# A change to a kernel

A Trainium2 kernel in raw Bass. Each change is traced through the code before it is run; then its result is given, and at the end why.

## The inputs

From the reference program:

~~~python
kernel_name = 'mk_conv_preact_d1_conv_nchw64_bc1bca'
_drawn_inputs = setup_inputs
def setup_inputs(seed: int = 0):
    np.random.seed(seed)
    _w = jnp.asarray
    def _rec_inputs():
        import jax
        import jax.numpy as jnp
        _gk = jax.random.key(seed)
        x = -7.109e-05 + 0.9999 * jax.random.normal(jax.random.fold_in(_gk, 1), (16, 64, 256, 256), jnp.float32)
        return x
    x = _rec_inputs()
    def _L0_conv_setup():
        import jax, jax.numpy as jnp
        import numpy as np
        EPS = 1e-08
        QMAX = 127.0
        def _act_quant(x):
            xc = jnp.clip(x, -8.0, 8.0)
            s = jnp.maximum(jnp.max(jnp.abs(jax.lax.stop_gradient(xc))), EPS) / QMAX
            x_int = jnp.clip(jnp.round(xc / s), -QMAX, QMAX)
            return xc + jax.lax.stop_gradient(x_int * s - xc)
        def _weight_quant(w):
            s = jnp.maximum(jnp.mean(jnp.abs(w), axis=(1, 2, 3), keepdims=True), EPS)
            w_q = jnp.clip(jnp.round(w / s), -1.0, 1.0)
            return w + jax.lax.stop_gradient(w_q * s - w)
        key = jax.random.key(seed)
        k1, k2 = jax.random.split(key)
        x = jax.random.normal(k1, (16, 64, 256, 256), dtype=jnp.float32)
        w = jax.random.normal(k2, (64, 64, 1, 1), dtype=jnp.float32) * np.sqrt(2.0 / 64.0)
        return {'x': x, 'weight': w}
    _L0_conv_all = _L0_conv_setup()
    _L0_conv_in = {k: v for k, v in _L0_conv_all.items() if k in ('weight', )}
    del _L0_conv_all
    return {
        "x": x,
        "L0_conv_weight": _L0_conv_in["weight"],
    }
def setup_inputs(seed=0):
    import zlib
    import numpy as np
    out = dict(_drawn_inputs(seed))
    spreads = {}
    factors = {}
    for name, (base, spread) in spreads.items():
        noise = np.random.default_rng([zlib.crc32(name.encode()), seed]).standard_normal(out[name].shape)
        drawn = base * np.exp(spread * noise) if base else spread * noise
        out[name] = jnp.asarray(drawn.astype(out[name].dtype))
    for name, factor in factors.items():
        out[name] = (out[name] * factor).astype(out[name].dtype)
    return out
~~~

## The kernel

This version passes the check below. Lines that stand in the diff are not repeated here, as marked.

~~~python
from contextlib import ExitStack
import concourse.bass as bass
from concourse import mybir
ALU = mybir.AluOpType
ACT = mybir.ActivationFunctionType
AX_X = mybir.AxisListType.X
F32 = mybir.dt.float32
BF16 = mybir.dt.bfloat16
I16 = mybir.dt.int16
P = 128
COLS = 4096
HALF = COLS // 2
KEPT = 5
RING1 = 7
RING2 = 8
SLOTS = RING1 + KEPT
TURN = 2 * RING1
PRE = 8
BANK = 512
GROUPS_NORM = 32
GN_EPS = 1e-5
QUANT_EPS = 1e-8
QMAX = 127.0
CLIP = 8.0
PIECES = 3
FOLD = PIECES * BANK
PLAIN = COLS - 2 * FOLD
def preact_quant_conv_kernel(nc: bass.Bass, x: bass.AP, weight: bass.AP, out: bass.AP):
    B, C, H, W = x.shape
    PIX = H * W
    CO = weight.shape[0]
    assert CO == C and 2 * C == P
    group_size = C // GROUPS_NORM * PIX
    TILES = B
    TC = C * PIX // (P * COLS)
    CHUNKS = TILES * TC
    N1 = CHUNKS - TC
    REST = TC - KEPT
    USES = REST + N1
# ... lines 40 to 45 stand in the diff
    BLOCK2 = BLOCK1 // TC
    OWN = P // TC
    assert GC == 4 and BLOCK1 == 32 and BLOCK2 == 4 and OWN == GC * BLOCK2
    assert PRE + TURNS * TURN == N1 and TURNS * KEPT_PART == KEPT * COLS and KEPT_PART % BANK == 0
    assert TC < EARLY <= 2 * TC and TC == RING2 and REST <= RING1
    flat = x.rearrange("b c h w -> (b c h w)")
    x_chunks = flat.rearrange("(k p f) -> k p f", p=P, f=COLS)
    x_rows = flat.rearrange("(t p c f) -> t c p f", p=P, c=TC, f=COLS)
    out_rows = out.rearrange("b c h w -> (b c h w)").rearrange("(t p c f) -> t c p f", p=P, c=TC, f=COLS)
    w_rows = weight.rearrange("o i a b -> o (i a b)")
    with ExitStack() as ctx:
        def sb(name, shape, dt=F32):
            return ctx.enter_context(nc.sbuf_tensor(name, shape, dt))
        def sem(name):
            return ctx.enter_context(nc.semaphore(name))
        ring = sb("ring", [P, SLOTS, COLS])
        halves = ring[:, :, :].rearrange("p s (h f) -> p (s h) f", h=2)
        kept_parts = ring[:, RING1:SLOTS, :].rearrange("p s f -> p (s f)").rearrange("p (t e) -> p t e", e=KEPT_PART)
        levels = sb("levels", [P, 2, HALF], I16)
        ints = levels[:, :, :].bitcast(BF16)
        shared = levels[:, :, :].rearrange("p h f -> p (h f)").bitcast(F32)
        folded = [shared[:, n * BANK:(n + 1) * BANK] for n in range(PIECES)]
        first_sums = sb("first_sums", [P, TC])
# ... lines 69 to 80 stand in the diff
        out_scale = sb("out_scale", [P, 1])
        w_small = sb("w_small", [P, 4])
        w_lhsT = sb("w_lhsT", [P, P], BF16)
        ident = sb("ident", [P, P])
# ... lines 85 to 91 stand in the diff
            taken[0] += cols
            assert taken[0] <= HALF
            return shared[:, taken[0] - cols:taken[0]]
        w_dup = small(C)
        w_below = small(C)
        w_half = small(C // 2).bitcast(BF16)
        w_tern = small(P // 2).bitcast(BF16)
        ident_bf = small(P // 2).bitcast(BF16)
        in_block1 = small(P // BLOCK1)
# ... lines 101 to 110 stand in the diff
        first_mean_ps = banks[:, 2, 0:1]
        w_ps = banks[:, 3, 0:P]
        pair_junk = product[:, 1, :]
# ... lines 114 to 121 stand in the diff
        masks_ready = sem("masks_ready")
        ident_ready = sem("ident_ready")
        matrices_ready = sem("matrices_ready")
        w_tern_ready = sem("w_tern_ready")
        w_transposed = sem("w_transposed")
        w_lhsT_ready = sem("w_lhsT_ready")
        kept_loaded = [sem(f"kept_loaded{c}") for c in range(KEPT)]
        first_summed = sem("first_summed")
        first_mean_made = sem("first_mean_made")
        first_mean_kept = sem("first_mean_kept")
        kept_squared = sem("kept_squared")
        first_merged = sem("first_merged")
        grouped = [sem(f"grouped{s}") for s in range(RING1)]
        x_folded = sem("x_folded")
        piece_summed = sem("piece_summed")
        part_made = sem("part_made")
        mean_kept = sem("mean_kept")
# ... lines 139 to 153 stand in the diff
        scaled = sem("scaled")
        clip_done = sem("clip_done")
        multiplied = sem("multiplied")
        combined = sem("combined")
        kept_stored = [sem(f"kept_stored{c}") for c in range(KEPT)]
        stored = [sem(f"stored{s}") for s in range(SLOTS)]
        def slot1(i):
            return (i + SHIFT) % RING1
        def loads1(i, t):
            first = [k for k in range(RING1) if slot1(k) == slot1(i)][0]
            return t * (16 * TURN // RING1) + 16 * ((i - first) // RING1 + 1)
        def slot2(t, c):
            if isinstance(t, int) and t * TC + c < EARLY:
# ... lines 167 to 172 stand in the diff
            return t + ((c - EARLY) // RING2 + 2)
        block = ctx.enter_context(nc.Block())
        @block.sync
        def _(sp):
            for c in range(KEPT):
                sp.dma_start(ring[:, RING1 + c, :], x_rows[0, c]).then_inc(kept_loaded[c], 16)
            for i in range(REST):
                sp.dma_start(ring[:, slot1(i), :], x_rows[0, KEPT + i]).then_inc(grouped[slot1(i)], 16)
            def load1(g, t):
                i = REST + g
                if i >= RING1:
                    sp.wait_ge(maxed, t * TURN + (i - RING1 + 1))
                sp.dma_start(ring[:, slot1(i), :], x_chunks[t * TURN + (TC + g)]).then_inc(grouped[slot1(i)], 16)
            for g in range(PRE):
                load1(g, 0)
            with sp.Fori(0, TURNS) as t:
                for g in range(PRE, PRE + TURN):
                    load1(g, t)
            def load2(t, c):
                s = slot2(t, c)
                m = t * TC + c
# ... lines 194 to 200 stand in the diff
            for c in range(KEPT, TC):
                load2(0, c)
            for c in range(TC):
                load2(1, c)
            with sp.Fori(2, TILES) as t:
# ... lines 206 to 212 stand in the diff
        @block.gpsimd
        def _(pool):
            pool.memset(own_chunk[:, :], 1.0).then_inc(filled, 1)
            pool.memset(in_block1, 1.0).then_inc(filled, 1)
            pool.memset(in_block2, 1.0).then_inc(filled, 1)
# ... lines 218 to 224 stand in the diff
            tables = [(own_chunk[:, :], OWN), (in_block1, BLOCK1), (in_block2, BLOCK2)]
            for table, width in tables:
                pool.affine_select(out=table, in_=table, compare_op=ALU.is_ge, fill=0.0, base=0,
                                   pattern=[[-width, P // width]], channel_multiplier=1).then_inc(masked, 1)
            pool.wait_ge(masked, 3)
            for table, width in tables:
                pool.affine_select(out=table, in_=table, compare_op=ALU.is_ge, fill=0.0, base=width - 1,
                                   pattern=[[width, P // width]], channel_multiplier=-1).then_inc(masks_ready, 1)
            def fold(g, t):
                i = REST + g
                chunk = ring[:, slot1(i), :]
                pool.wait_ge(grouped[slot1(i)], loads1(i, t))
                for n in range(PIECES):
                    if isinstance(t, int) and t == 0 and g == 0:
                        pool.wait_ge(first_summed, 1)
                    elif n + 1 < PIECES:
                        pool.wait_ge(piece_summed, t * (TURN * (PIECES - 1)) + ((g - 1) * (PIECES - 1) + n + 1))
                    else:
                        pool.wait_ge(part_made, t * TURN + g)
                    a = PLAIN + n * BANK
                    pool.tensor_tensor(folded[n], chunk[:, a:a + BANK], chunk[:, a + FOLD:a + FOLD + BANK],
                                       ALU.add).then_inc(x_folded, 1)
            for g in range(PRE):
                fold(g, 0)
            with pool.Fori(0, TURNS) as t:
                for g in range(PRE, PRE + TURN):
                    fold(g, t)
        @block.scalar
        def _(act):
            for h in range(2):
                act.dma_start(w_dup[h:P:2, :], w_rows).then_inc(w_loaded, 16)
            def close(g, t):
# ... lines 257 to 327 stand in the diff
            store(TILES - 1, TC - 1)
        @block.vector
        def _(dve):
            steps = [0]
            def then(instruction):
# ... lines 333 to 339 stand in the diff
                                    .broadcast_to([P, TC, GC, BLOCK2]),
                                    1.0, None, ALU.mult).then_inc(matrices_ready, 1)
            then(nc.vector.tensor_reduce(parity, ident[:, :].rearrange("p (i h) -> p h i", h=2), AX_X, ALU.add))
            dve.wait_ge(masks_ready, 3)
            for m, table, width in ((neg_mean1, in_block1, BLOCK1), (neg_mean2, in_block2, BLOCK2)):
                nc.vector.tensor_scalar(m[:, :].rearrange("p (q e) -> p q e", e=width),
                                        table.rearrange("p (q e) -> p q e", e=1).broadcast_to([P, P // width, width]),
                                        -1.0 / group_size, None, ALU.mult).then_inc(matrices_ready, 1)
            dve.wait_ge(w_loaded, 32)
            then(nc.vector.tensor_reduce(w_small[:, 0:1], w_dup, AX_X, ALU.add, apply_absolute_value=True))
            then(nc.vector.tensor_scalar(w_small[:, 1:2], w_small[:, 0:1], 1.0 / C, QUANT_EPS, ALU.mult, ALU.max))
            then(nc.vector.tensor_scalar(w_small[:, 2:3], w_small[:, 1:2], 0.5, None, ALU.mult))
            then(nc.vector.tensor_scalar(w_small[:, 3:4], w_small[:, 1:2], -0.5, None, ALU.mult))
            then(nc.vector.tensor_scalar(w_below, w_dup, w_small[:, 3:4], None, ALU.is_lt))
            then(nc.vector.scalar_tensor_tensor(w_half, w_dup, w_small[:, 2:3], w_below, ALU.is_gt, ALU.subtract))
            nc.vector.tensor_tensor(w_tern.rearrange("p (i h) -> p i h", h=2),
                                    w_half.rearrange("p (i h) -> p i h", h=1).broadcast_to([P, C, 2]),
                                    parity.rearrange("p (i h) -> p i h", i=1).broadcast_to([P, C, 2]),
                                    ALU.mult).then_inc(w_tern_ready, 1)
            dve.wait_ge(w_transposed, 1)
            nc.vector.tensor_copy(w_lhsT[:, :], w_ps).then_inc(w_lhsT_ready, 1)
            for c in range(TC):
                if c < KEPT:
                    s = RING1 + c
                    dve.wait_ge(kept_loaded[c], 16)
                else:
                    s = slot1(c - KEPT)
                    dve.wait_ge(grouped[s], loads1(c - KEPT, 0))
                then(nc.vector.scalar_tensor_tensor(pair_junk, halves[:, 2 * s, :], 0.0, halves[:, 2 * s + 1, :],
# ... lines 369 to 469 stand in the diff
                i = REST + g
                if not (isinstance(t, int) and t == 0 and g < 2):
                    pe.wait_ge(mean_kept, t * TURN + (g - 1))
                pe.wait_ge(grouped[slot1(i)], loads1(i, t))
                for n in range(PLAIN // BANK):
                    pe.matmul(parts_ps[g % 2], neg_mean1[:, :], ring[:, slot1(i), n * BANK:(n + 1) * BANK],
                              start=(n == 0), stop=False)
                for n in range(PIECES):
                    pe.wait_ge(x_folded, t * (TURN * PIECES) + (g * PIECES + n + 1))
                    pe.matmul(parts_ps[g % 2], neg_mean1[:, :], folded[n], start=False,
                              stop=(n + 1 == PIECES)).then_inc(piece_summed if n + 1 < PIECES else part_made, 1)
            pe.wait_ge(first_summed, 1)
# ... lines 482 to 514 stand in the diff
_OUTS = [((16, 64, 256, 256), 'float32')]
def kernel(**inputs):
    import numpy as _np
    import concourse.bacc as _bacc
    from concourse import mybir as _mybir
    from concourse.bass_utils import run_bass_kernel_spmd as _run
    nc = _bacc.Bacc("TRN2", target_bir_lowering=False, num_devices=1)
    arrays, args = {}, []
    for name in _INS:
        a = _np.ascontiguousarray(inputs[name])
        arrays[f"in_{name}_dram"] = a
        args.append(nc.dram_tensor(f"in_{name}_dram", a.shape, _mybir.dt.from_np(a.dtype), kind="ExternalInput").ap())
    for i, (shape, dtype) in enumerate(_OUTS):
        dt = _mybir.dt.from_np(_np.dtype(dtype))
        args.append(nc.dram_tensor(f"out_{i}_dram", shape, dt, kind="ExternalOutput").ap())
    preact_quant_conv_kernel(nc, *args)
    r = _run(nc, [arrays], core_ids=[0])
    return r.results[0]["out_0_dram"]
~~~

## The check

Each version is built for the chip and then run in the instruction-level simulator with its race detector on. The run must end, and the outputs must be finite and agree with the reference within bounds. A version can fail by a data race, a semaphore race, a deadlock, NaN or inf, wrong values, a read of memory that it has not written, or a refusal by the build. The simulator fills memory that was never written with NaN and refuses most reads of bytes that still belong to an earlier tile. The race detector takes semaphore waits and drains, with what follows from them, as order. Queue order serves between TensorE's matmuls and transposes, except in the row-tile case below; on another engine it does not order a compute instruction's write after an earlier compute instruction's read, whatever the distance. It also counts as data races, when nothing orders them, two engines on one PSUM bank and 32-partition quadrant, reads included; two matmuls from different row tiles of one tiling mode into one bank and quadrant; and two Pool instructions in which different Q7 cores both read or both write the same 16 partitions, the cores being counted from each operand's start partition. A wait on an engine's compute instruction covers its earlier compute instructions. Most reads of SBUF or PSUM bytes last written under another tensor's name are refused, padding included.

## Change 1, to the kernel above

~~~diff
--- before.py
+++ after.py
@@ -40,6 +40,9 @@
     TURNS = (N1 - PRE) // TURN
     SHIFT = (-(USES - RING1)) % RING1
     KEPT_PART = KEPT * COLS // TURNS
+    SOON = N1 + 1 - TURN
+    EXTRA = 2
+    HALVED = 2
     EARLY = min(SLOTS + KEPT, 2 * TC - 1)
     GC = P // (group_size // COLS)
     BLOCK1 = P // GC
@@ -69,12 +72,16 @@
         first_sum = sb("first_sum", [P, 1])
         first_sq_sums = sb("first_sq_sums", [P, REST + TURNS])
         first_sq_maxs = sb("first_sq_maxs", [P, REST + TURNS])
+        tail_sum = sb("tail_sum", [P, 1])
+        tail_max = sb("tail_max", [P, 1])
+        eps = sb("eps", [P, 1])
         group_stats = sb("group_stats", [P, 2, N1 + 1])
         square_sums = sb("square_sums", [P, N1 + 1])
         square_maxs = sb("square_maxs", [P, N1 + 1])
         largest = sb("largest", [P, 1])
-        peak = sb("peak", [1, 2])
+        largest_so_far = sb("largest_so_far", [P, 2])
         amax = sb("amax", [P, 8])
+        by_row = sb("by_row", [P, 2, TILES - 1, TC])
         row_stats = sb("row_stats", [P, 2, TILES])
         act_affine = sb("act_affine", [P, 2, TILES])
         tile_affine = sb("tile_affine", [P, 2, 2, 1])
@@ -85,7 +92,6 @@
         neg_mean1 = sb("neg_mean1", [P, P])
         neg_mean2 = sb("neg_mean2", [P, P])
         pick = sb("pick", [P, P])
-        ones_row = sb("ones_row", [1, P])
         own_chunk = sb("own_chunk", [P, TC])
         taken = [0]
         def small(cols):
@@ -101,10 +107,10 @@
         in_block2 = small(P // BLOCK2)
         heads1 = small(P // BLOCK1)
         parity = small(2)
+        taken[0] = FOLD
         var_eps = small(N1 + 1)
         std = small(N1 + 1)
         work = small(2 * (N1 + 1)).rearrange("p (s n) -> p s n", s=2)
-        by_row = small(2 * N1).rearrange("p (s t k) -> p s t k", s=2, k=TC)
         product = ctx.enter_context(nc.psum_tensor("product", [P, 2, HALF], F32))
         banks = product[:, :, :].rearrange("p h (b n) -> p (h b) n", n=BANK)
         parts_ps = [banks[:, b, :] for b in range(2)]
@@ -114,8 +120,7 @@
         kept_squares = product[:, :, :].rearrange("p h f -> p (h f)")[:, 2 * HALF - KEPT_PART:2 * HALF]
         var_ps = banks[:, 2, 0:N1 + 1]
         picked_ps = banks[:, 3, 0:2 * (N1 + 1)]
-        row_ps = banks[0:1, 0, 0:P]
-        peak_ps = banks[:, 1, 0:1]
+        row_ps = banks[:, 0, 0:P]
         w_loaded = sem("w_loaded")
         filled = sem("filled")
         masked = sem("masked")
@@ -139,15 +144,15 @@
         squared = sem("squared")
         maxed = sem("maxed")
         var_made = sem("var_made")
-        var_kept = sem("var_kept")
         std_guess = sem("std_guess")
         rows_maxed = sem("rows_maxed")
         row_turned = sem("row_turned")
         picked = sem("picked")
         peak_kept = sem("peak_kept")
-        peak_spread = sem("peak_spread")
         amax_guess = sem("amax_guess")
+        stats_ready = sem("stats_ready")
         quant_ready = sem("quant_ready")
+        affine_ready = sem("affine_ready")
         vec_step = sem("vec_step")
         loaded = [sem(f"loaded{s}") for s in range(SLOTS)]
         tile_affine_set = sem("tile_affine_set")
@@ -167,6 +172,8 @@
                 m = t * TC + c
                 return RING1 + m if m < KEPT else m - KEPT
             return (c - EARLY + 2 * TC) % RING2
+        def at_quarter(q):
+            return slice(q % 2 * (HALF // 2), (q % 2 + 1) * (HALF // 2))
         def uses2(t, c):
             if isinstance(t, int) and t * TC + c < EARLY:
                 return 1
@@ -194,7 +201,7 @@
                 if isinstance(t, int) and m < SLOTS:
                     sp.wait_ge(maxed, USES - SLOTS + m + 1)
                 elif isinstance(t, int) and m < EARLY:
-                    sp.wait_ge(kept_stored[m - SLOTS], 16)
+                    sp.wait_ge(kept_stored[m - SLOTS], 32 if m - SLOTS < HALVED else 16)
                 else:
                     sp.wait_ge(stored[s], 16 * (uses2(t, c) - 1))
                 sp.dma_start(ring[:, s, :], x_rows[t, c]).then_inc(loaded[s], 16)
@@ -206,7 +213,7 @@
                 for c in range(TC):
                     load2(t, c)
             for c in range(KEPT):
-                sp.wait_ge(kept_stored[c], 16)
+                sp.wait_ge(kept_stored[c], 32 if c < HALVED else 16)
             for s in range(RING1 + EARLY - SLOTS):
                 last = max(m for m in range(KEPT, CHUNKS) if slot2(m // TC, m % TC) == s)
                 sp.wait_ge(stored[s], 16 * uses2(last // TC, last % TC))
@@ -218,7 +225,8 @@
             pool.memset(heads1, 0.0).then_inc(filled, 1)
             pool.memset(ident[:, :], 0.0).then_inc(filled, 1)
             pool.memset(ident_bf, 0.0).then_inc(filled, 1)
-            pool.wait_ge(filled, 6)
+            pool.memset(eps[:, :], GN_EPS).then_inc(filled, 1)
+            pool.wait_ge(filled, 7)
             for m, width, n in ((ident[:, :], 1, P), (ident_bf, 1, P), (heads1, BLOCK1, P // BLOCK1)):
                 pool.affine_select(out=m, in_=m, compare_op=ALU.not_equal, fill=1.0, base=0,
                                    pattern=[[-width, n]], channel_multiplier=1).then_inc(ident_ready, 1)
@@ -257,71 +265,110 @@
                 k = t * TURN + g
                 act.wait_ge(part_made, k + 1)
                 nc.scalar.activation(parts_ps[g % 2], parts_ps[g % 2], ACT.Copy,
-                                     accum_out=group_stats[:, 0, bass.ds(k, 1)]).then_inc(mean_kept, 1)
+                                     accum_out=group_stats[:, 0, bass.ds(k + 1, 1)]).then_inc(mean_kept, 1)
             def squares(g, t):
                 k = t * TURN + g
                 chunk = ring[:, slot1(REST + g), :]
                 act.wait_ge(mean_kept, k + 1)
-                nc.scalar.activation(chunk, chunk, ACT.Square, bias=group_stats[:, 0, bass.ds(k, 1)],
-                                     accum_out=square_sums[:, bass.ds(k, 1)]).then_inc(squared, 1)
+                nc.scalar.activation(chunk, chunk, ACT.Square, bias=group_stats[:, 0, bass.ds(k + 1, 1)],
+                                     accum_out=square_sums[:, bass.ds(k + 1, 1)]).then_inc(squared, 1)
+            def squares_of_last():
+                act.wait_ge(mean_kept, N1)
+                for h, total in ((0, square_sums[:, N1:N1 + 1]), (1, tail_sum[:, :])):
+                    part = halves[:, 2 * slot1(USES - 1) + h, :]
+                    nc.scalar.activation(part, part, ACT.Square, bias=group_stats[:, 0, N1:N1 + 1],
+                                         accum_out=total).then_inc(squared, 1)
             def squares_of_rest(i):
                 chunk = ring[:, slot1(i), :]
                 act.wait_ge(first_mean_kept, 1)
-                nc.scalar.activation(chunk, chunk, ACT.Square, bias=group_stats[:, 0, N1:N1 + 1],
+                nc.scalar.activation(chunk, chunk, ACT.Square, bias=group_stats[:, 0, 0:1],
                                      accum_out=first_sq_sums[:, i:i + 1]).then_inc(squared, 1)
-            def squares_of_kept(t):
-                nc.scalar.activation(kept_squares, kept_parts[:, bass.ds(t, 1), :], ACT.Square,
-                                     bias=group_stats[:, 0, N1:N1 + 1],
-                                     accum_out=first_sq_sums[:, bass.ds(t + REST, 1)]).then_inc(kept_squared, 1)
-            def turn(t, last=False):
-                for g in range(PRE, PRE + TURN):
-                    if not (last and g + 1 == PRE + TURN):
-                        close(g + 1, t)
-                    squares(g, t)
-                    if g == PRE + 1:
-                        squares_of_kept(t)
+            def squares_of_kept(j):
+                nc.scalar.activation(kept_squares, kept_parts[:, bass.ds(j, 1), :], ACT.Square,
+                                     bias=group_stats[:, 0, 0:1],
+                                     accum_out=first_sq_sums[:, bass.ds(j + REST, 1)]).then_inc(kept_squared, 1)
+            def roots(n, first, cols):
+                act.wait_ge(var_made, n)
+                nc.scalar.activation(std[:, first:first + cols], var_ps[:, first:first + cols], ACT.Sqrt,
+                                     scale=-1.0, bias=eps[:, :]).then_inc(std_guess, 1)
+            act.wait_ge(filled, 7)
+            nc.scalar.activation(amax[:, 7:8], eps[:, :], ACT.Sqrt)
             for i in range(REST):
                 squares_of_rest(i)
             close(0, 0)
             for g in range(PRE):
                 close(g + 1, 0)
                 squares(g, 0)
+                if g == 1:
+                    squares_of_kept(0)
             with act.Fori(0, TURNS - 1) as t:
-                turn(t)
-            turn(TURNS - 1, last=True)
-            act.wait_ge(var_kept, 1)
-            nc.scalar.activation(std, var_eps, ACT.Sqrt).then_inc(std_guess, 1)
-            act.wait_ge(peak_spread, 1)
-            nc.scalar.activation(amax[:, 0:1], peak_ps, ACT.Sqrt).then_inc(amax_guess, 1)
+                for g in range(PRE, PRE + TURN):
+                    close(g + 1, t)
+                    squares(g, t)
+                    if g == PRE + 1:
+                        squares_of_kept(t + 1)
+            for g in range(PRE, PRE + TURN - 2):
+                close(g + 1, TURNS - 1)
+                squares(g, TURNS - 1)
+                if g == PRE + 4:
+                    roots(1, 0, SOON)
+            squares(PRE + TURN - 2, TURNS - 1)
+            close(PRE + TURN - 1, TURNS - 1)
+            squares_of_last()
+            roots(2, SOON, TURN)
+            act.wait_ge(peak_kept, 1)
+            nc.scalar.activation(amax[:, 1:2], amax[:, 0:1], ACT.Sqrt).then_inc(amax_guess, 1)
             act.wait_ge(quant_ready, 1)
             def store(t, c):
                 s = slot2(t, c)
                 done = kept_stored[c] if isinstance(t, int) and t == 0 and c < KEPT else stored[s]
-                act.wait_ge(combined, t * (2 * TC) + 2 * (c + 1))
+                act.wait_ge(combined, EXTRA + t * (2 * TC) + 2 * (c + 1))
                 act.dma_start(out_rows[t, c], ring[:, s, :]).then_inc(done, 16)
+            def store_half(c, h):
+                act.wait_ge(combined, 2 * (h + 1) if c == 0 else EXTRA + 2 * c + (h + 1))
+                act.dma_start(out_rows[0, c][:, h * HALF:(h + 1) * HALF],
+                              halves[:, 2 * slot2(0, c) + h, :]).then_inc(kept_stored[c], 16)
+            act.wait_ge(kept_loaded[0], 16)
+            for q in range(4):
+                nc.scalar.activation(levels[:, q // 2, at_quarter(q)], halves[:, 2 * slot2(0, 0) + q // 2, at_quarter(q)],
+                                     ACT.Identity, bias=act_affine[:, 1, 0:1],
+                                     scale=act_affine[:, 0, 0:1]).then_inc(scaled, 1)
+            store_half(0, 0)
+            for c in range(1, TC):
+                s = slot2(0, c)
+                if c < KEPT:
+                    act.wait_ge(kept_loaded[c], 16)
+                else:
+                    act.wait_ge(loaded[s], 16)
+                for h in range(2):
+                    act.wait_ge(multiplied, EXTRA + (2 * c + h - 1))
+                    nc.scalar.activation(levels[:, h, :], halves[:, 2 * s + h, :], ACT.Identity,
+                                         bias=act_affine[:, 1, 0:1], scale=act_affine[:, 0, 0:1]).then_inc(scaled, 1)
+                    if c == 1:
+                        store_half(h, 1 - h)
+                    elif c == 2 and h == 0:
+                        store_half(1, 1)
+                if c > 2:
+                    store(0, c - 1)
+            act.wait_ge(affine_ready, 1)
             def row_tile(t):
                 for c in range(TC):
                     a = c // (TC // 2)
                     if c % (TC // 2) == 0:
                         nc.scalar.activation(tile_affine[:, a, :, :], act_affine[:, :, bass.ds(t, 1)],
                                              ACT.Copy).then_inc(tile_affine_set, 1)
-                        act.wait_ge(tile_affine_set, t * 2 + (a + 1))
+                        act.wait_ge(tile_affine_set, t * 2 + (a - 1))
                     s = slot2(t, c)
-                    if isinstance(t, int) and t == 0 and c < KEPT:
-                        act.wait_ge(kept_loaded[c], 16)
-                    else:
-                        act.wait_ge(loaded[s], 16 * uses2(t, c))
+                    act.wait_ge(loaded[s], 16 * uses2(t, c))
                     for h in range(2):
-                        if not (isinstance(t, int) and t == 0 and c == 0):
-                            act.wait_ge(multiplied, t * (2 * TC) + (2 * c + h - 1))
+                        act.wait_ge(multiplied, t * (2 * TC) + (EXTRA + 2 * c + h - 1))
                         nc.scalar.activation(levels[:, h, :], halves[:, 2 * s + h, :], ACT.Identity,
                                              bias=tile_affine[:, a, 1, :],
                                              scale=tile_affine[:, a, 0, :]).then_inc(scaled, 1)
                     if c > 0:
                         store(t, c - 1)
-                    elif not (isinstance(t, int) and t == 0):
+                    else:
                         store(t - 1, TC - 1)
-            row_tile(0)
             row_tile(1)
             with act.Fori(2, TILES) as t:
                 row_tile(t)
@@ -333,7 +380,6 @@
                 steps[0] += 1
                 instruction.then_inc(vec_step, 1)
                 dve.wait_ge(vec_step, steps[0])
-            nc.vector.memset(ones_row[:, :], 1.0).then_inc(matrices_ready, 1)
             dve.wait_ge(ident_ready, 3)
             nc.vector.tensor_scalar(pick[:, :].rearrange("p (k j e) -> p k j e", k=TC, j=GC),
                                     heads1.rearrange("p (k j e) -> p k j e", k=1, e=1)
@@ -369,101 +415,130 @@
                                                     ALU.add, ALU.add, accum_out=first_sums[:, c:c + 1]))
             nc.vector.tensor_reduce(first_sum[:, :], first_sums[:, :], AX_X, ALU.add).then_inc(first_summed, 1)
             dve.wait_ge(first_mean_made, 1)
-            nc.vector.tensor_copy(group_stats[:, 0, N1:N1 + 1], first_mean_ps).then_inc(first_mean_kept, 1)
+            nc.vector.tensor_copy(group_stats[:, 0, 0:1], first_mean_ps).then_inc(first_mean_kept, 1)
             def maxima(g, t):
                 k = t * TURN + g
                 dve.wait_ge(squared, k + (REST + 1))
-                nc.vector.tensor_reduce(square_maxs[:, bass.ds(k, 1)], ring[:, slot1(REST + g), :], AX_X,
+                nc.vector.tensor_reduce(square_maxs[:, bass.ds(k + 1, 1)], ring[:, slot1(REST + g), :], AX_X,
                                         ALU.max).then_inc(maxed, 1)
             def maxima_of_rest(i):
                 dve.wait_ge(squared, i + 1)
                 nc.vector.tensor_reduce(first_sq_maxs[:, i:i + 1], ring[:, slot1(i), :], AX_X,
                                         ALU.max).then_inc(maxed, 1)
-            def maxima_of_kept(t):
-                dve.wait_ge(kept_squared, t + 1)
-                return nc.vector.tensor_reduce(first_sq_maxs[:, bass.ds(t + REST, 1)], kept_squares, AX_X, ALU.max)
-            def merge_first():
-                nc.vector.tensor_reduce(square_sums[:, N1:N1 + 1], first_sq_sums[:, :], AX_X,
-                                        ALU.add).then_inc(first_merged, 1)
-                then(nc.vector.tensor_reduce(square_maxs[:, N1:N1 + 1], first_sq_maxs[:, :], AX_X, ALU.max))
-            def turn(t, last=False):
-                for g in range(PRE, PRE + TURN):
-                    if last and g + 1 == PRE + TURN:
-                        dve.wait_ge(var_made, 1)
-                        nc.vector.tensor_scalar(var_eps, var_ps, -1.0, GN_EPS,
-                                                ALU.mult, ALU.add).then_inc(var_kept, 1)
-                    maxima(g, t)
-                    if g == PRE + 1:
-                        if last:
-                            then(maxima_of_kept(t))
-                            merge_first()
-                        else:
-                            maxima_of_kept(t)
+            def maxima_of_kept(j):
+                dve.wait_ge(kept_squared, j + 1)
+                return nc.vector.tensor_reduce(first_sq_maxs[:, bass.ds(j + REST, 1)], kept_squares, AX_X, ALU.max)
+            half_rstd = group_stats[:, 1, :]
+            rstd_square = work[:, 1, :]
+            def statistics(n, first, cols):
+                at = slice(first, first + cols)
+                dve.wait_ge(var_made, n)
+                nc.vector.tensor_scalar(var_eps[:, at], var_ps[:, at], -1.0, GN_EPS, ALU.mult, ALU.add)
+                dve.wait_ge(std_guess, n)
+                then(nc.vector.reciprocal(work[:, 0, at], std[:, at]))
+                then(nc.vector.tensor_tensor(work[:, 1, at], work[:, 0, at], var_eps[:, at], ALU.mult))
+                then(nc.vector.tensor_tensor(work[:, 0, at], work[:, 1, at], std[:, at], ALU.add))
+                then(nc.vector.reciprocal(half_rstd[:, at], work[:, 0, at]))
+                nc.vector.tensor_tensor(rstd_square[:, at], half_rstd[:, at], half_rstd[:, at],
+                                        ALU.mult).then_inc(stats_ready, 1)
+                dve.wait_ge(stats_ready, n)
+            def largest_of(n, first, cols):
+                at = slice(first, first + cols)
+                then(nc.vector.tensor_tensor(work[:, 0, at], square_maxs[:, at], rstd_square[:, at], ALU.mult))
+                then(nc.vector.tensor_reduce(largest_so_far[:, n:n + 1], work[:, 0, at], AX_X, ALU.max))
             for i in range(REST):
                 maxima_of_rest(i)
             for g in range(PRE):
                 maxima(g, 0)
+                if g == 1:
+                    maxima_of_kept(0)
             with dve.Fori(0, TURNS - 1) as t:
-                turn(t)
-            turn(TURNS - 1, last=True)
-            half_rstd = group_stats[:, 1, :]
-            dve.wait_ge(std_guess, 1)
-            then(nc.vector.reciprocal(work[:, 0, :], std))
-            then(nc.vector.tensor_tensor(work[:, 1, :], work[:, 0, :], var_eps, ALU.mult))
-            then(nc.vector.tensor_tensor(work[:, 0, :], work[:, 1, :], std, ALU.add))
-            then(nc.vector.reciprocal(half_rstd, work[:, 0, :]))
+                for g in range(PRE, PRE + TURN):
+                    maxima(g, t)
+                    if g == PRE + 1:
+                        maxima_of_kept(t + 1)
+            for g in range(PRE, PRE + TURN - 1):
+                maxima(g, TURNS - 1)
+                if g == PRE:
+                    nc.vector.tensor_reduce(square_sums[:, 0:1], first_sq_sums[:, :], AX_X,
+                                            ALU.add).then_inc(first_merged, 1)
+                    then(nc.vector.tensor_reduce(square_maxs[:, 0:1], first_sq_maxs[:, :], AX_X, ALU.max))
+                elif g == PRE + 6:
+                    statistics(1, 0, SOON)
+                    largest_of(0, 0, SOON)
+            last_slot = slot1(USES - 1)
+            dve.wait_ge(squared, USES)
+            then(nc.vector.tensor_reduce(square_maxs[:, N1:N1 + 1], halves[:, 2 * last_slot, :], AX_X, ALU.max))
+            dve.wait_ge(squared, USES + 1)
+            statistics(2, SOON, TURN)
+            largest_of(1, SOON, TURN)
+            then(nc.vector.tensor_reduce(largest_so_far[:, 0:1], largest_so_far[:, :], AX_X, ALU.max))
+            nc.vector.tensor_reduce(tail_max[:, :], halves[:, 2 * last_slot + 1, :], AX_X, ALU.max).then_inc(maxed, 1)
             dve.wait_ge(maxed, USES)
-            then(nc.vector.tensor_tensor(work[:, 0, :], square_maxs[:, :], half_rstd, ALU.mult))
-            then(nc.vector.tensor_tensor(work[:, 1, :], work[:, 0, :], half_rstd, ALU.mult))
-            nc.vector.tensor_reduce(largest[:, :], work[:, 1, :], AX_X, ALU.max).then_inc(rows_maxed, 1)
-            dve.wait_ge(row_turned, 1)
-            then(nc.vector.tensor_reduce(peak[:, 0:1], row_ps, AX_X, ALU.max))
-            then(nc.vector.tensor_scalar(peak[:, 0:1], peak[:, 0:1], 4.0, CLIP * CLIP, ALU.mult, ALU.min))
-            nc.vector.tensor_scalar(peak[:, 1:2], peak[:, 0:1], QUANT_EPS * QUANT_EPS, None,
-                                    ALU.max).then_inc(peak_kept, 1)
+            nc.vector.scalar_tensor_tensor(largest[:, :], tail_max[:, :], rstd_square[:, N1:N1 + 1],
+                                           largest_so_far[:, 0:1], ALU.mult, ALU.max).then_inc(rows_maxed, 1)
             own = own_chunk[:, :].rearrange("p (t k) -> p t k", t=1).broadcast_to([P, TILES - 1, TC])
             dve.wait_ge(picked, 1)
-            for i in range(2):
-                at = picked_ps[:, i * (N1 + 1):i * (N1 + 1) + N1].rearrange("p (t k) -> p t k", k=TC)
-                then(nc.vector.tensor_tensor(by_row[:, i, :, :], at, own, ALU.mult))
-            then(nc.vector.tensor_reduce(row_stats[:, :, 1:TILES], by_row, AX_X, ALU.add))
-            then(nc.vector.tensor_copy(row_stats[:, :, 0:1], group_stats[:, :, N1:N1 + 1]))
+            def own_rows(i):
+                at = picked_ps[:, i * (N1 + 1) + 1:(i + 1) * (N1 + 1)].rearrange("p (t k) -> p t k", k=TC)
+                return nc.vector.tensor_tensor(by_row[:, i, :, :], at, own, ALU.mult)
+            own_rows(0)
+            dve.wait_ge(row_turned, 1)
+            then(nc.vector.tensor_reduce(amax[:, 2:3], row_ps, AX_X, ALU.max))
+            nc.vector.tensor_scalar(amax[:, 0:1], amax[:, 2:3], 0.25 * CLIP * CLIP, 0.25 * QUANT_EPS * QUANT_EPS,
+                                    ALU.min, ALU.max).then_inc(peak_kept, 1)
+            then(own_rows(1))
+            dve.wait_ge(peak_kept, 1)
             dve.wait_ge(amax_guess, 1)
-            then(nc.vector.reciprocal(amax[:, 1:2], amax[:, 0:1]))
-            then(nc.vector.tensor_tensor(amax[:, 2:3], amax[:, 1:2], peak_ps, ALU.mult))
-            then(nc.vector.tensor_tensor(amax[:, 3:4], amax[:, 2:3], amax[:, 0:1], ALU.add))
-            then(nc.vector.reciprocal(amax[:, 4:5], amax[:, 3:4]))
-            then(nc.vector.tensor_scalar(amax[:, 5:6], amax[:, 4:5], 4.0 * QMAX, None, ALU.mult))
-            then(nc.vector.tensor_scalar(act_affine[:, 0, :], row_stats[:, 1, :], amax[:, 5:6], None, ALU.mult))
-            then(nc.vector.tensor_tensor(act_affine[:, 1, :], act_affine[:, 0, :], row_stats[:, 0, :], ALU.mult))
-            nc.vector.tensor_scalar(out_scale[:, :], amax[:, 3:4], 0.5 / QMAX, w_small[:, 1:2],
-                                    ALU.mult, ALU.mult).then_inc(quant_ready, 1)
-            dve.wait_ge(quant_ready, 1)
-            def quantise(h, u):
+            then(nc.vector.reciprocal(amax[:, 3:4], amax[:, 1:2]))
+            then(nc.vector.scalar_tensor_tensor(amax[:, 4:5], amax[:, 3:4], amax[:, 0:1], amax[:, 1:2],
+                                                ALU.mult, ALU.add))
+            then(nc.vector.reciprocal(amax[:, 5:6], amax[:, 4:5]))
+            then(nc.vector.tensor_scalar(act_affine[:, 0, 0:1], half_rstd[:, 0:1], amax[:, 5:6], 2.0 * QMAX,
+                                         ALU.mult, ALU.mult))
+            nc.vector.tensor_tensor(act_affine[:, 1, 0:1], act_affine[:, 0, 0:1], group_stats[:, 0, 0:1],
+                                    ALU.mult).then_inc(quant_ready, 1)
+            then(nc.vector.tensor_scalar(out_scale[:, :], amax[:, 4:5], 1.0 / QMAX, w_small[:, 1:2],
+                                         ALU.mult, ALU.mult))
+            def affine_of_rest():
+                then(nc.vector.tensor_reduce(row_stats[:, :, 1:TILES], by_row[:, :, :, :], AX_X, ALU.add))
+                then(nc.vector.tensor_scalar(act_affine[:, 0, 1:TILES], row_stats[:, 1, 1:TILES], amax[:, 5:6], 2.0 * QMAX,
+                                             ALU.mult, ALU.mult))
+                nc.vector.tensor_tensor(act_affine[:, 1, 1:TILES], act_affine[:, 0, 1:TILES], row_stats[:, 0, 1:TILES],
+                                        ALU.mult).then_inc(affine_ready, 1)
+            def quantise(h, u, at=slice(0, HALF)):
                 dve.wait_ge(scaled, u + 1)
-                nc.vector.tensor_scalar(ints[:, h, :], levels[:, h, :], QMAX, -QMAX,
+                nc.vector.tensor_scalar(ints[:, h, at], levels[:, h, at], QMAX, -QMAX,
                                         ALU.min, ALU.max).then_inc(clip_done, 1)
-            def combine(s, h, u):
+            def combine(s, h, u, at=slice(0, HALF)):
                 dve.wait_ge(multiplied, u + 1)
-                part = halves[:, 2 * s + h, :]
-                nc.vector.scalar_tensor_tensor(part, product[:, h, :], out_scale[:, :], part,
+                part = halves[:, 2 * s + h, at]
+                nc.vector.scalar_tensor_tensor(part, product[:, h, at], out_scale[:, :], part,
                                                ALU.mult, ALU.add).then_inc(combined, 1)
-            quantise(0, 0)
-            def row_tile(t, last=False):
-                for c in range(TC):
+            quantise(0, 0, at_quarter(0))
+            for q in range(4):
+                if q < 3:
+                    quantise((q + 1) // 2, q + 1, at_quarter(q + 1))
+                else:
+                    quantise(0, 4)
+                combine(slot2(0, 0), q // 2, q, at_quarter(q))
+            def row_tile(t, first=0, last=False):
+                for c in range(first, TC):
                     for h in range(2):
-                        u = t * (2 * TC) + (2 * c + h)
+                        u = t * (2 * TC) + (EXTRA + 2 * c + h)
                         if not (last and c + 1 == TC and h == 1):
                             quantise(1 - h, u + 1)
                         combine(slot2(t, c), h, u)
-            row_tile(0)
+                    if isinstance(t, int) and t == 0 and c == 3:
+                        affine_of_rest()
+            row_tile(0, first=1)
             row_tile(1)
             with dve.Fori(2, TILES - 1) as t:
                 row_tile(t)
             row_tile(TILES - 1, last=True)
         @block.tensor
         def _(pe):
-            pe.wait_ge(matrices_ready, 4)
+            pe.wait_ge(matrices_ready, 3)
             pe.wait_ge(w_tern_ready, 1)
             pe.matmul(w_ps, w_tern, ident_bf, start=True, stop=True).then_inc(w_transposed, 1)
             def part(g, t):
@@ -482,33 +557,42 @@
             pe.matmul(first_mean_ps, neg_mean2[:, :], first_sum[:, :], start=True, stop=True).then_inc(first_mean_made, 1)
             for g in range(PRE):
                 part(g, 0)
-            with pe.Fori(0, TURNS) as t:
+            with pe.Fori(0, TURNS - 1) as t:
                 for g in range(PRE, PRE + TURN):
                     part(g, t)
-            pe.wait_ge(first_merged, 1)
-            pe.matmul(var_ps[:, N1:N1 + 1], neg_mean2[:, :], square_sums[:, N1:N1 + 1], start=True, stop=True)
-            pe.wait_ge(squared, USES)
-            pe.matmul(var_ps[:, 0:N1], neg_mean1[:, :], square_sums[:, 0:N1], start=True, stop=True).then_inc(var_made, 1)
-            pe.wait_ge(rows_maxed, 1)
-            pe.matmul(row_ps, largest[:, :], ident[:, :], start=True, stop=True).then_inc(row_turned, 1)
+            for g in range(PRE, PRE + TURN):
+                part(g, TURNS - 1)
+                if g == PRE + 3:
+                    pe.wait_ge(first_merged, 1)
+                    pe.matmul(var_ps[:, 0:1], neg_mean2[:, :], square_sums[:, 0:1], start=True, stop=True)
+                    pe.wait_ge(squared, REST + SOON - 1)
+                    pe.matmul(var_ps[:, 1:SOON], neg_mean1[:, :], square_sums[:, 1:SOON],
+                              start=True, stop=True).then_inc(var_made, 1)
+            pe.wait_ge(squared, USES + 1)
+            pe.matmul(var_ps[:, SOON:N1 + 1], neg_mean1[:, :], square_sums[:, SOON:N1 + 1], start=True, stop=False)
+            pe.matmul(var_ps[:, N1:N1 + 1], neg_mean1[:, :], tail_sum[:, :], start=False, stop=True).then_inc(var_made, 1)
+            pe.wait_ge(stats_ready, 2)
             pe.matmul(picked_ps, pick[:, :], group_stats[:, :, :].rearrange("p s n -> p (s n)"),
                       start=True, stop=True).then_inc(picked, 1)
-            pe.wait_ge(peak_kept, 1)
-            pe.matmul(peak_ps, ones_row[:, :], peak[:, 1:2], start=True, stop=True).then_inc(peak_spread, 1)
+            pe.wait_ge(rows_maxed, 1)
+            pe.matmul(row_ps, largest[:, :].broadcast_to([P, P]), ident[:, :], start=True, stop=True).then_inc(row_turned, 1)
             pe.wait_ge(w_lhsT_ready, 1)
-            pe.wait_ge(quant_ready, 1)
-            def row_tile(t):
-                for c in range(TC):
+            def unit(u, h, first, cols, used):
+                pe.wait_ge(clip_done, u + 1)
+                if used is not None:
+                    pe.wait_ge(combined, used)
+                for n in range(first, first + cols):
+                    mm = pe.matmul(product[:, h, n * BANK:(n + 1) * BANK], w_lhsT[:, :],
+                                   ints[:, h, n * BANK:(n + 1) * BANK], start=True, stop=True)
+                mm.then_inc(multiplied, 1)
+            for q in range(4):
+                unit(q, q // 2, q % 2 * 2, 2, None)
+            def row_tile(t, first=0):
+                for c in range(first, TC):
                     for h in range(2):
-                        u = t * (2 * TC) + (2 * c + h)
-                        pe.wait_ge(clip_done, u + 1)
-                        if not (isinstance(t, int) and t == 0 and c == 0):
-                            pe.wait_ge(combined, u - 1)
-                        for n in range(HALF // BANK):
-                            mm = pe.matmul(product[:, h, n * BANK:(n + 1) * BANK], w_lhsT[:, :],
-                                           ints[:, h, n * BANK:(n + 1) * BANK], start=True, stop=True)
-                        mm.then_inc(multiplied, 1)
-            row_tile(0)
+                        u = t * (2 * TC) + (EXTRA + 2 * c + h)
+                        unit(u, h, 0, HALF // BANK, u - 1)
+            row_tile(0, first=1)
             with pe.Fori(1, TILES) as t:
                 row_tile(t)
 _INS = ['x', 'L0_conv_weight']
~~~

### Trace

1. Hunks in order.
 - Constants: SOON, EXTRA, HALVED.
 - SBUF: tail_sum, tail_max, eps, largest_so_far and by_row come in; peak and ones_row go.
 - `taken[0] = FOLD` moves var_eps, std and work inside `shared`.
 - PSUM: row_ps becomes 128 partitions of bank 0; peak_ps goes.
 - Semaphores: var_kept and peak_spread go; stats_ready and affine_ready come.
 - sync: kept_stored thresholds become 32 for c < 2.
 - gpsimd: eps memset, `filled` 7.
 - scalar: statistics columns shift by one, the last chunk is squared in halves, Sqrt reads var_ps directly in two rounds (`roots`), tile 0 starts in quarters.
 - vector: `statistics` and `largest_of` in two rounds, new amax chain, quarters.
 - tensor: the variance matmuls split in two rounds, row_ps by a broadcast largest, `unit`.

2. Constants. TC = 8, TILES = 16, N1 = 120, REST = 3, USES = 123, TURN = 14, PRE = 8, TURNS = 8, SOON = 107, KEPT_PART = 2560, FOLD = 1536. In the last turn t = 7, g = PRE means k = 106 and g = PRE + 13 means k = 119. `PRE + TURNS * TURN` = 120 still holds.

3. Space. ring takes 196608 bytes and levels 8192, together 204800. The other printed tensors come to about 5700 bytes, by_row's 960 included, so about 210500 against about 212800 usable. Per-tensor padding of at most 31 bytes on some thirty names stays inside that. In `shared`, 1536 + 121 + 121 + 242 = 2020, at most 2048.

4. Does the new place of var_eps, std and work meet live data? `folded` covers columns 0 to 1535, so the early round does not touch it. Columns 1536 to 2019 are part of levels half 1, which ACT writes only after `act.wait_ge(quant_ready, 1)`. That increment comes after every DVE use of work, and a wait covers earlier instructions. by_row, read later in `affine_of_rest`, has its own tensor. No clash.

5. Does the first variance round have its inputs? Columns 1 to 106 are k = 0 to 105. `pe.wait_ge(squared, REST + SOON - 1)` is 109 = 3 + 106, exactly k = 105. Column 0 waits for first_merged, issued by DVE after maxima at k = 106, and kept parts 0 to 7 were squared by t = 6. PE stands at g = PRE + 3 (k = 109) by then; k = 106 needs nothing from PE beyond it. No cycle.

6. Are square_maxs columns 0 to 106 complete for `largest_of(0, 0, SOON)`? It runs after maxima(PRE + 6), k = 112, use i = 115. The load of that chunk waited for maxed 109, which covers uses 0 to 108, so k = 105. Column 0 went through `then`. This one closes exactly.

7. Bank 2 in round 1: do ACT and DVE both read var_ps at once? ACT issues `roots(1, 0, SOON)` after squares(PRE + 4). DVE reaches `statistics(1, ...)` after maxima(PRE + 6), which waits squared 116, incremented by squares of k = 112. ACT issues that after roots(1), and a wait on it covers the earlier Sqrt. Round 1's pair of reads is ordered.

8. Bank 2 in round 2: the same question. PE waits squared 124 (3 + 119 + 2) and then writes var_ps columns 107 to 120, raising var_made to 2. ACT has, after squares_of_last:
 `act.wait_ge(var_made, n)`, then `activation(std[:, first:first + cols], var_ps[...], ACT.Sqrt ...)`.
 DVE has `dve.wait_ge(squared, USES + 1)`, then `dve.wait_ge(var_made, n)`, then `tensor_scalar(var_eps[:, at], var_ps[:, at], ...)`, and only afterwards `dve.wait_ge(std_guess, n)`.
 squared 124 comes from squares_of_last, which precedes roots(2), so it does not cover the Sqrt. var_made 2 releases both engines together. Nothing makes the DVE read wait for std_guess 2, and nothing makes ACT wait for the DVE read. Both read bank 2 on all four quadrants. The Trainium skill's PSUM page says that a ScalarE read and a VectorE read of one bank and quadrant together raise a collision, and the check counts reads. The removed chain had DVE read var_ps, raise var_kept, and ACT read only SBUF; that order is gone. This is an unordered pair.

9. Also bank 2: PE's second write against DVE's round-1 read. DVE's read stands after maxima of k = 112 and before k = 113. PE's wait on squared 124 leads through ACT to the load of k = 119, use 122, which waited for maxed 116, so k = 112. That maxima precedes the read of statistics(1) and does not cover it. stats_ready is waited for only after these matmuls. A second unordered pair, PE write against DVE read, though remote in time.

10. Values of the second round. `start=True, stop=False` over columns 107 to 120 clears bits in bank 2 and sets those columns; the tail matmul with start=False then adds to column 120. Columns 0 to 106 keep their data. Sound on the numbers.

11. Phase two, briefly. Four quarter units make multiplied and combined 4 after chunk 0; later units use u = EXTRA + 2c + h, so c = 1, h = 0 is u = 4. `store_half(1, 0)` waits combined 5, which is that unit, already scaled by ACT. kept_stored 0 and 1 receive two increments of 16 and are awaited at 32. tile_affine_set for t = 1 is awaited at 1 and 2. No hang appears.

12. Weighing. The build and the counts look sound, and finite correct values are expected. The fault met on every run of the detector is step 8: ScalarE's Sqrt and VectorE's tensor_scalar both read var_ps in bank 2 after var_made 2 with no order between them. Step 9 adds a weaker pair of the same kind. The forecast is a data race on a PSUM bank.

Verdict before the run: it fails with a data race (chance of passing: 5 in 100).

### Result

The version failed with a data race.

~~~text
PsumBankConflict: PSUM bank conflict (core 0): PE WRITE(product) and the earlier DVE READ(product) both use PSUM bank 2, partitions 0-31, and nothing orders them: the earlier instruction is DVE instruction #149 and engine PE is only synchronized with DVE instructions through #148.
Prior Instruction I-1410 : DVE TensorScalarPtr wait:S[var_made]>=1 out=[dt.float32@levels_set+1536:[[2048, 128], [1, 107]]] in=[dt.float32@product_set+1024:[[4096, 128], [1, 107]], -1, 0.00001] op0=AluOpType.mult reverse0=False op1=AluOpType.add reverse1=False apply_transpose=False is_tensor_scalar_addr=False is_scalar_tensor_tensor=False is_tensor_tensor_scan=False negate_second_output=False 
Current Instruction I-2298 :  PE Matmult wait:S[squared]>=124 out=[dt.float32@product_set+1131:[[4096, 128], [1, 14]]] in=[dt.float32@square_sums_set+107:[[121, 128], [1, 14]], dt.float32@neg_mean1_set:[[128, 128], [1, 128]]] start_tensor_calc=True stop_tensor_calc=False tile_size=(128, 128) tile_position=(0, 0) 
~~~

## Trying a fix

Step 9 names this pair: PE's second variance write, I-2298, against DVE #149, round 1's `var_ps` read; PE's wait reaches only #148. PE needs `stats_ready` 1 first. Step 8's second-round reads are the same slip: DVE must await `std_guess` before reading.

~~~diff
--- before.py
+++ after.py
@@ -434,6 +434,6 @@
                 at = slice(first, first + cols)
                 dve.wait_ge(var_made, n)
+                dve.wait_ge(std_guess, n)
                 nc.vector.tensor_scalar(var_eps[:, at], var_ps[:, at], -1.0, GN_EPS, ALU.mult, ALU.add)
-                dve.wait_ge(std_guess, n)
                 then(nc.vector.reciprocal(work[:, 0, at], std[:, at]))
                 then(nc.vector.tensor_tensor(work[:, 1, at], work[:, 0, at], var_eps[:, at], ALU.mult))
@@ -570,4 +570,5 @@
                               start=True, stop=True).then_inc(var_made, 1)
             pe.wait_ge(squared, USES + 1)
+            pe.wait_ge(stats_ready, 1)
             pe.matmul(var_ps[:, SOON:N1 + 1], neg_mean1[:, :], square_sums[:, SOON:N1 + 1], start=True, stop=False)
             pe.matmul(var_ps[:, N1:N1 + 1], neg_mean1[:, :], tail_sum[:, :], start=False, stop=True).then_inc(var_made, 1)
~~~

`stats_ready` 1 follows the round 1 read, so PE's second write is ordered after it. `std_guess` 2 comes from the second Sqrt, so the two readers no longer overlap. Neither wait closes a cycle: round 1 needs only `var_made` 1 and `std_guess` 1, and the second Sqrt needs nothing from DVE's second round. The remaining risk is a fault in the second phase, hidden until now behind this stop; the quarter counts appear consistent, so a pass is likely. Chance of passing: 86 in 100.

The patched version passed the check.

The pass confirms that the reported pair is now ordered and that no fault hidden behind it remains for the check. It does not prove the `std_guess` hunk, which no run tested alone; the patched version was not run on a chip. The patch cures the fault. In round two VectorE's `var_ps` read now follows ScalarE's Sqrt, with which it must not overlap on one bank; in round one the two were ordered already. TensorE also waits for the rest of round one's `statistics`, which is more than the read alone needs.

## Why change 1 failed

The PSUM page of the Trainium skill has accesses guarded by bank and quadrant, so disjoint columns give no order, and a wait on a compute instruction's increment covers that instruction, the earlier compute instructions of its engine and what these had waited for; here the chain ends at VectorE's #148, one instruction before the read. Before the change both variance matmuls preceded the single VectorE read, and ScalarE took its root from SBUF after `var_kept`.

On a chip an actual overlap is a collision with wrong data. Whether the reported pair overlaps is unclear: a load, the folding and the squares lie between. The ScalarE pair is released by one `var_made` value, so a collision there is likely, not run.

The trace in hindsight. The forecast was right in its kind of failure, but not in the pair. Step 9 found the reported pair and took it as secondary.

Step 12 is false: "The fault met on every run of the detector is step 8". The detector stopped at TensorE's round-two write, which must come before the reads of step 8, since those wait for `var_made` 2; the pair of step 9 is therefore met first.

Step 8's pair stands in the printed code of the failing version, and no run reports it; the patched version has neither pair.

To carry over. When two engines use one PSUM bank and quadrant, check that the waits before the later access lead, directly or through other engines, to an increment on a compute instruction or a drain of the other engine, issued at or after each of its earlier accesses, reads and disjoint columns included; a chain that reaches only the instruction before that access leaves it uncovered.
